# A change to a kernel

A Trainium2 kernel in raw Bass. Each change is traced through the code before it is run; then its result is given, and at the end why.

## The inputs

From the reference program:

~~~python
kernel_name = 'mk_perceiver_d1_seqx_r4_5efe26'
~~~

The reference program's inputs, by name, type and shape:

~~~text
x: float32 [1, 256, 512]
ctx_2048: float32 [1, 4096, 512]
mask_BxS2_bk0: bool [1, 4096]
L0_attn_w_qkv: float32 [512, 1536]
L0_attn_w_out: float32 [512, 512]
L0_attn_q_gain: float32 [16]
L0_ffn_gate_w: float32 [512, 64]
L0_ffn_gate_proj_w: float32 [64, 512, 192]
L0_ffn_up_proj_w: float32 [64, 512, 192]
L0_ffn_down_proj_w: float32 [64, 192, 512]
~~~

## The kernel

This version passes the check below. Parts that the changes do not touch are left out, as marked.

~~~python
import numpy as np
import concourse.bass as bass
from concourse import mybir
from contextlib import ExitStack
F32 = mybir.dt.float32
BF16 = mybir.dt.bfloat16
F32R = mybir.dt.float32r
I32 = mybir.dt.int32
U8 = mybir.dt.uint8
ALU = mybir.AluOpType
ACT = mybir.ActivationFunctionType
AX = mybir.AxisListType
P = 128
TOK, D = 256, 512
TH = TOK // P
DC = D // P
# ... lines 17 to 20 left out
HEADS, HD = 16, 32
HG = 4
EXP_N, TOPK, INTER = 64, 8, 192
TEAM = 4
TEAMS = EXP_N // TEAM
BLK = P // TEAM
RING = 4
LAPS = TEAMS // RING
EARLY = 3
FIXED = EARLY * TEAM
LATE = TEAMS - EARLY
AHEAD = 20000
MAIN_I = P
TAIL_I = INTER - MAIN_I
EPS_LN, EPS_UNIT = 1e-5, 1e-6
# ... lines 36 to 42 stand in the diff
    with es:
        def sb(name, shape, dt=F32):
            return es.enter_context(nc.sbuf_tensor(name, shape, dt))
        def sem(name):
            return es.enter_context(nc.semaphore(name))
        psum = es.enter_context(nc.psum_tensor("psum", [P, 8, 512], F32))
        bank = [psum[:, i, :] for i in range(8)]
        ident = sb("ident", [P, P])
        ident_b = sb("ident_b", [P, P], BF16)
        causal_b = sb("causal_b", [P, 3, P], BF16)
        order_row = sb("order_row", [EXP_N, EXP_N])
        order_col = sb("order_col", [EXP_N, 1])
        turn_row = sb("turn_row", [EXP_N, EXP_N])
        warm = sb("warm", [1, 1])
# ... lines 57 to 66 stand in the diff
        ones_f = sb("ones_f", [P, HD])
        later_b = sb("later_b", [P, TH, TOK], BF16)
        col_i = sb("col_i", [P, 1])
        row8 = sb("row8", [NG, NG])
        x_sb = sb("x_sb", [P, TH, D])
        xn = sb("xn", [P, TH, D])
        xnT = sb("xnT", [P, DC, TOK])
# ... lines 74 to 86 left out
        after = sb("after", [NG, 1])
        before = sb("before", [NG, 1])
        plan = sb("plan", [1, 16], I32)
        any_valid = sb("any_valid", [P, 1])
        GU_W = DC * INTER
        DOWN_AT = 2 * GU_W
        TAIL_AT = DOWN_AT + D
        SLOT_W = TAIL_AT + D // 2
        TEAM_W = TEAM * SLOT_W
        store = sb("store", [P, RING * TEAM_W + 7168])
        def carver(at, end):
            pos = [at]
            def carve(shape, dt=F32):
                n = int(np.prod(shape[1:])) * (4 if dt == F32 else 2) // 4
                assert pos[0] + n <= end, (pos, n, end)
                a = store[:, pos[0]:pos[0] + n]
                pos[0] += n
                if dt != F32:
                    a = a.bitcast(dt)
                names = "abcd"[:len(shape) - 1]
                if len(names) > 1:
                    a = a.rearrange(f"p ({' '.join(names)}) -> p {' '.join(names)}",
                                    **{k: v for k, v in zip(names[:-1], shape[1:])})
                return a
            return carve
        ring = [store[:, r * TEAM_W:(r + 1) * TEAM_W].rearrange("p (e n) -> p e n", e=TEAM) for r in range(RING)]
        LAST = EARLY * TEAM_W
        END = RING * TEAM_W + 7168
        carve = carver(LAST - TEAM_W, LAST)
# ... lines 116 to 118 left out
        carve = carver(LAST, END)
# ... lines 120 to 123 left out
        carve = carver(LAST + DC * 4 * D, END)
# ... lines 125 to 129 left out
        qkT = carve([P, HG, 2 * TOK])
        carve = carver(LAST, LAST + DC * 3 * D)
        s_probs = carve([P, 2, 4, 3 * P])
        s_probsT = carve([P, 3, 4, P])
        y_inv = carve([P, TOK])
        carve = carver(RING * TEAM_W, END)
        xparts = carve([P, TH, 3, DC, P], BF16)
        rest = carve([P, TH, DC, P])
# ... lines 138 to 141 left out
        size = carve([P, 1])
        turn = carve([P, EXP_N])
        chosen_b = carve([P, TH, EXP_N], BF16)
# ... lines 145 to 159 stand in the diff
        hid_twice = hid[:, P:].rearrange("p (r h) -> p r h", h=2)
        hidT = carve([P, 3, P])
        m_run = sb("m_run", [P, TH])
# ... lines 163 to 168 left out
        r_sum = sb("r_sum", [P, TH, 2])
        r_pair = sb("r_pair", [P, TH])
# ... lines 171 to 191 left out
        turns = sb("turns", [1, EXP_N], I32)
        cnt_i = sb("cnt_i", [1, TEAMS], I32)
        radix = sb("radix", [1, TEAMS])
        lane_radix = sb("lane_radix", [1, EXP_N])
# ... lines 196 to 202 stand in the diff
        s_gpc = sem("gpsimd_chain")
        s_dve = sem("dve_chain")
        s_dvl = sem("dve_loop_chain")
# ... lines 206 to 261 left out
        s_rw = sem("router_weights_ready")
# ... lines 263 to 266 left out
        s_tnp = sem("tables_in_turn_order_in_psum")
        s_tn = sem("tables_in_turn_order")
        s_warm = sem("silu_table_in")
        s_htt = sem("tails_of_hid_turned")
# ... lines 271 to 273 left out
        s_xp = sem("third_parts_ready")
        s_trn = sem("turn_table_ready")
        s_lst = sem("turn_lists_in_psum")
        s_cnt = sem("rounds_and_team_words_ready")
        s_pks = sem("packed_counts_ready")
        s_set = sem("presets_ready")
# ... lines 280 to 291 stand in the diff
        s_xg = sem("gathered_in_psum")
        s_xgc = sem("gathered_ready")
        s_w = [sem(f"weights_loaded_{r}") for r in range(RING)]
        s_gu = sem("gate_up_in_psum")
        s_si = sem("silu_ready")
        s_h = sem("hidden_ready")
        s_htp = sem("hiddenT_in_psum")
        s_ht = sem("hiddenT_ready")
        s_y = sem("expert_out_in_psum")
        s_ws = sem("slot_weight_ready")
        s_yh = sem("weighted_out_first_part")
        s_yl = sem("weighted_out_second_part")
# ... lines 304 to 309 left out
        class Chain:
            def __init__(self, eng, s, base=0):
                self.eng, self.s, self.base, self.n = eng, s, base, 0
            def step(self, ins, wait=True):
                self.n += 1
                ins.then_inc(self.s, 1)
                if wait:
                    self.wait()
            def wait(self):
# ... lines 319 to 321 left out
        def _(sp):
# ... lines 323 to 363 left out
            done = sp.alloc_register("sp_done")
            sp.reg_mov(done, 0)
            def reload(q, r):
                sp.reg_add(done, done, (sp.snap(left) & 7) + 1)
                sp.reg_mov(left, sp.snap(left) >> 3)
                team = team_of(word_of(q))
# ... lines 370 to 388 left out
        def rotate(eng, ch, h, src, dst, parts):
            cos = cs_sb[:, h, 0, :].unsqueeze(1).to_broadcast([P, HEADS // 2, HD // 2])
            sin = cs_sb[:, h, 1, :].unsqueeze(1).to_broadcast([P, HEADS // 2, HD // 2])
            pairs, out = (t.rearrange("p (a d) -> p a d", d=2 * HD) for t in (src, dst))
# ... lines 393 to 421 left out
        def _(pool):
# ... lines 423 to 430 left out
            pool.affine_select(out=later_b[:, :, :], in_=later_b[:, :, :], compare_op=ALU.is_gt, fill=0.0,
                               base=0, pattern=[[-P, TH], [1, TOK]], channel_multiplier=-1).then_inc(s_const, 1)
# ... lines 433 to 451 left out
            pairs = turn_row[:, FIXED:EXP_N - TEAM].rearrange("p (m k j) -> p m k j", k=2, j=TEAM)
# ... lines 453 to 457 left out
            pool.iota(slot_no[:, :, :], pattern=[[BLK, TOK // BLK], [1, BLK]], base=1, channel_multiplier=0,
                      allow_small_or_imprecise_dtypes=True).then_inc(s_tables, 1)
            pool.wait_ge(s_small, 32)
            for h in range(TH):
                pool.wait_ge(s_rawq, h + 1)
                if h:
                    pool.wait_ge(s_rotq, h)
                    ch.wait()
                rotate(pool, ch, h, qk_n[:, h, 0:D], qk_n[:, h, 0:D], rotq).then_inc(s_rotq, 1)
            pool.memset(place_T[:, :].bitcast(F32), 0.0).then_inc(s_mt, 1)
            pool.memset(y_parts[:, :, :].bitcast(F32), 0.0).then_inc(s_yl, 1)
            for q in range(TEAMS // 2):
                pool.memset(radix[:, q::TEAMS // 2], float(8 ** q)).then_inc(s_set, 1)
            for j in range(TEAM):
# ... lines 472 to 529 stand in the diff
            for h in range(TH):
                dve.memset(bank[4 + 2 * h], 0.0).then_inc(s_o, 1)
# ... lines 532 to 538 stand in the diff
            dve.tensor_reduce(flag_b[:, :], mask_u8[:, :], AX.X, ALU.max).then_inc(s_flag, 1)
            dve.wait_ge(s_flag, 1)
            ch.step(dve.tensor_copy(flag[:, :], flag_b[:, :]), wait=False)
            ch.step(dve.tensor_scalar(bias8[:, :], mask_u8[:, :], 1.0, BIG, ALU.subtract, ALU.mult))
            dve.wait_ge(s_pos, 1)
            ch.step(dve.tensor_scalar(after[:, :], col_i[0:NG, :], bank[2][0:NG, 1:2], bank[2][0:NG, 0:1], ALU.add, ALU.subtract))
            ch.step(dve.tensor_scalar(before[:, :], bank[2][0:NG, 0:1], after[:, :], flag[:, :], ALU.subtract, ALU.mult))
            dve.tensor_scalar(pick_b[:, :], row8[:, :], after[:, :], before[:, :], ALU.subtract, ALU.is_equal).then_inc(s_pick, 1)
            ch.step(dve.tensor_scalar(pick[:, :], row8[:, :], after[:, :], before[:, :], ALU.subtract, ALU.is_equal), wait=False)
            ch.step(dve.tensor_scalar(any_valid[:, :], bank[2][:, 1:2], 1.0, None, ALU.min), wait=False)
            ch.step(dve.memset(plan[:, :], 0))
            half_n = plan[0:1, 15:16]
            ch.step(dve.tensor_scalar(half_n, bank[2][0:1, 1:2], 1.0, None, ALU.add))
# ... lines 552 to 560 left out
            for half in range(2):
                ch.step(dve.tensor_reduce(side[:, half:half + 1], ident[:, half::2], AX.X, ALU.add), wait=False)
            ch.step(dve.tensor_reduce(lane[:, :], ident[:, :].rearrange("p (e s) -> p e s", e=TEAM), AX.X, ALU.add), wait=False)
            for h in range(TH):
                ch.step(dve.tensor_scalar(tok_b[:, h:h + 1], col_i[:, :], float(h * P), None, ALU.add), wait=False)
            dve.wait_ge(s_plan, 1)
            n = dve.value_load(plan[0:1, 15:16], min_val=1, max_val=NG // 2)
            STEPS = 13
            with dve.Fori(0, n) as i:
                lc = Chain(dve, s_dvl, base=i * STEPS)
                for h in range(TH):
                    dve.wait_ge(s_o, 2 * i + h + 1)
                    dve.scalar_tensor_tensor(o_acc[:, h], o_acc[:, h], alpha[:, h:h + 1], bank[4 + 2 * h],
                                             ALU.mult, ALU.add).then_inc(s_oc, 1)
# ... lines 575 to 581 left out
                def first_max(h):
# ... lines 583 to 585 left out
                    lc.step(dve.tensor_tensor(m_low[:, hs], m_run[:, hs], m_grp[:, 0, hs], ALU.max), wait=False)
                def second_max(h):
# ... lines 588 to 591 left out
                    lc.step(dve.tensor_tensor(m_new[:, hs], m_low[:, hs], m_grp[:, 1, hs], ALU.max))
                    dve.tensor_tensor(m_diff[:, hs], m_run[:, hs], m_new[:, hs], ALU.subtract).then_inc(s_md, 1)
# ... lines 594 to 603 left out
                copy_probsT(1)
                dve.wait_ge(s_md, 2 * i + 2)
# ... lines 606 to 612 stand in the diff
            ch.step(dve.tensor_scalar(o_scale[:, :], o_scale[:, :], any_valid[:, :], None, ALU.mult))
            ch.step(dve.tensor_tensor(a_scale[:, :], alpha[:, :], o_scale[:, :], ALU.mult))
            for h in range(TH):
                ch.step(dve.scalar_tensor_tensor(x_sb[:, h], o_acc[:, h], a_scale[:, h:h + 1], x_sb[:, h],
                                                 ALU.mult, ALU.add), wait=False)
            ch.wait()
            for h in range(TH):
                dve.wait_ge(s_o, 2 * n + h + 1)
                dve.scalar_tensor_tensor(x_sb[:, h], bank[4 + 2 * h], o_scale[:, h:h + 1], x_sb[:, h],
                                         ALU.mult, ALU.add).then_inc(s_x1, 1)
# ... lines 623 to 627 left out
            for h in range(TH):
                dve.wait_ge(s_sq, 2 * h + 2)
                keys = qk_n[:, h, D:2 * D]
                ch.step(rotate(dve, ch, h, bank[3 * h + 1], keys, rotk), wait=False)
# ... lines 632 to 642 left out
                ch.step(dve.tensor_scalar(q_neg[:, h], head_r[:, h, 0:HEADS], -1.0, None, ALU.mult), wait=False)
# ... lines 644 to 657 left out
            for g in range(HG):
# ... lines 659 to 666 left out
                if g + 1 < HG:
                    dve.wait_ge(s_pv, g + 1)
                    ch.step(dve.reciprocal(y_inv, bank[1][:, TOK:2 * TOK]))
                    dve.tensor_tensor(xnT[:, g, :], bank[1][:, 0:TOK], y_inv, ALU.mult).then_inc(s_yn, 1)
            halves = [slice(h * P, (h + 1) * P) for h in range(TH)]
            for h, half in enumerate(halves):
                dve.wait_ge(s_den, h + 1)
                ch.step(dve.reciprocal(y_inv[:, half], bank[2 + h][:, half]), wait=False)
            for h, half in enumerate(halves):
                dve.wait_ge(s_pv, HG + h)
                ch.wait()
# ... lines 678 to 693 left out
            ch.step(dve.tensor_reduce(rsum[:, :], rexp, AX.X, ALU.add))
            ch.step(dve.reciprocal(rsum[:, :], rsum[:, :]))
            dve.tensor_tensor(rw, rexp, rsum[:, :].unsqueeze(2).to_broadcast([P, TH, EXP_N]), ALU.mult).then_inc(s_rw, 1)
# ... lines 697 to 699 left out
            ch.step(dve.tensor_scalar(size_key[0:EXP_N], n_col, float(EXP_N), order_col[:, :], ALU.mult, ALU.add), wait=False)
            ch.step(dve.scalar_tensor_tensor(size_keys[0:EXP_N], n_row, float(EXP_N), order_row[:, :], ALU.mult, ALU.add), wait=False)
            ch.step(dve.tensor_copy(size[0:EXP_N], n_col))
            ch.step(dve.tensor_scalar(larger[0:EXP_N], size_keys[0:EXP_N], size_key[0:EXP_N], None, ALU.is_gt))
            ch.step(dve.tensor_reduce(place[0:EXP_N], larger[0:EXP_N], AX.X, ALU.add))
            dve.tensor_scalar(turn[0:EXP_N], turn_row[:, :], place[0:EXP_N], None, ALU.is_equal).then_inc(s_trn, 1)
            dve.wait_ge(s_rank, 1)
            dve.scalar_tensor_tensor(rank, bank[2][:, 0:TH * EXP_N].rearrange("p (h e) -> p h e", h=TH), 1.0,
                                     chosen_b, ALU.add, ALU.mult).then_inc(s_rk, 1)
# ... lines 709 to 719 stand in the diff
            ch.step(dve.tensor_scalar(cnt_i[:, :], cnt_i[:, :], BLK.bit_length() - 1, None, ALU.arith_shift_right))
# ... lines 721 to 748 stand in the diff
                                      bank[0][:, INTER + MAIN_I:2 * INTER].unsqueeze(2).to_broadcast([P, TAIL_I, 2]),
                                      ALU.mult).then_inc(s_h, 1)
                    dve.wait_ge(s_htp, v + 1)
                    dve.tensor_copy(hidT[:, 0], bank[1][:, 0:P]).then_inc(s_ht, 1)
# ... lines 753 to 766 stand in the diff
            dve.wait_ge(s_mm, 1)
            dve.tensor_copy(x_sb[:, 0], bank[4]).then_inc(s_fin, 1)
        @block.scalar
        def _(act):
# ... lines 771 to 773 left out
            act.activation(half_of_xnT(0), chunks(5), ACT.Copy).then_inc(s_xna, 1)
            act.wait_ge(s_plan, 1)
            n = act.value_load(plan[0:1, 15:16], min_val=1, max_val=NG)
            with act.Fori(0, n) as i:
                def copy_ctxT(j):
                    for c in (0, 2):
                        act.wait_ge(s_t, 2 * DC * i + DC * j + c + 1)
                        act.activation(ctxT[:, j, c], bank[c], ACT.Copy).then_inc(s_ta, 1)
                def exps(h):
                    act.wait_ge(s_nb, 2 * i + h + 1)
                    for j in range(2):
                        act.activation(probs[:, h, j], bank[4 + 2 * h + j], ACT.Exp, bias=nbias[:, h:h + 1], scale=XSCALE,
                                       accum_out=r_sum[:, h, j:j + 1]).then_inc(s_p, 1)
# ... lines 787 to 789 left out
                def copy_probsT(h):
                    act.wait_ge(s_pt, 4 * i + 2 * h + 1)
                    act.activation(probsT[:, h, 0], bank[2 * h].rearrange("p (k t) -> p k t", k=KC), ACT.Copy).then_inc(s_pta, 1)
# ... lines 793 to 801 left out
            act.activation(half_of_xnT(0), chunks(5), ACT.Copy).then_inc(s_xna, 1)
            for h in range(TH):
                act.wait_ge(s_qkv, 2 * h + 1)
                act.activation(qk_n[:, h, 0:D], bank[3 * h], ACT.Copy).then_inc(s_rawq, 1)
# ... lines 806 to 827 left out
            for g in range(HG):
                if g:
                    act.wait_ge(s_pv, g)
                for j in range(2):
                    act.wait_ge(s_spt, 3 * g + j + 1)
                    act.activation(s_probsT[:, j], bank[PT_BANKS[j]].rearrange("p (r t) -> p r t", r=4), ACT.Copy).then_inc(s_spa, 1)
# ... lines 834 to 836 left out
            def first_parts(h):
                act.wait_ge(s_xn, 2 * TH + h + 1)
                act.activation(xparts[:, h, 0], xn[:, h].rearrange("p (q c) -> p c q", c=DC), ACT.Copy).then_inc(s_xp1, 1)
            def second_parts(h):
                act.wait_ge(s_xr1, h + 1)
                act.activation(xparts[:, h, 1], rest[:, h], ACT.Copy).then_inc(s_xp2, 1)
            def copy_xnT(h):
                act.wait_ge(s_xnt, 2 * TH + h + 1)
                act.activation(half_of_xnT(h), chunks(6 + h), ACT.Copy).then_inc(s_xna, 1)
            first_parts(0)
            copy_xnT(0)
            act.activation(x_sb[:, 0], bank[4], ACT.Copy).then_inc(s_x2, 1)
# ... lines 849 to 855 left out
            def copy_gathered():
                act.activation(xs, bank[3].rearrange("p (c s) -> p c s", c=DC), ACT.Copy).then_inc(s_xgc, 1)
            act.wait_ge(s_flp, 2)
# ... lines 859 to 864 stand in the diff
            act.activation(warm[:, :], ntop[0:1, 0:1], ACT.Silu).then_inc(s_warm, 1)
            def rounds_of(q):
                count = act.value_load(rounds[0:1, bass.ds(q, 1)], min_val=1, max_val=TOK // BLK)
                with act.Fori(0, count):
# ... lines 869 to 884 stand in the diff
        @block.tensor
        def _(pe):
# ... lines 887 to 896 left out
            n = pe.value_load(plan[0:1, 15:16], min_val=1, max_val=NG // 2)
            pe.wait_ge(s_xna, 1)
            with pe.Fori(0, n) as i:
# ... lines 900 to 1009 left out
            for g in range(HG):
# ... lines 1011 to 1035 left out
                if g + 1 < HG:
                    weigh(bank[1], values, first_rows + second_rows)
                    weigh(bank[1][:, TOK:], ones, first_rows + second_rows).then_inc(s_pv, 1)
# ... lines 1039 to 1050 left out
                last.then_inc(s_op, 1)
            def keep_clock(b, times):
                for _ in range(times):
# ... lines 1054 to 1071 stand in the diff
                    if stop:
                        last.then_inc(s_mm, 1)
            pe.wait_ge(s_ch, 2)
            for dst, left, right in ((bank[3][0:EXP_N, EXP_N:2 * EXP_N], lambda h: ones_b[:, 0:EXP_N], lambda h: chosen_b[:, h]),
                                     (bank[3][0:EXP_N, 0:1], lambda h: chosen_b[:, h], lambda h: ones_b[:, 0:1])):
                for h in range(TH):
                    last = pe.matmul(dst, left(h), right(h), start=(h == 0), stop=(h == TH - 1))
# ... lines 1079 to 1088 left out
            def gather(chosen_slots):
                for c in range(DC):
                    for k, (part, h) in enumerate((part, h) for part in range(3) for h in range(TH)):
                        last = pe.matmul(bank[3][:, c * P:(c + 1) * P],
                                         xparts[:, h, part, c, :], chosen_slots[:, h * P:(h + 1) * P], start=(k == 0), stop=(k == 3 * TH - 1))
                last.then_inc(s_xg, 1)
            pe.wait_ge(s_rw, 1)
            flip(0)
            pe.wait_ge(s_trn, 1)
            pe.matmul(bank[1][0:1, 0:EXP_N], col_i[0:EXP_N, :], turn[0:EXP_N], start=True, stop=True)
            pe.matmul(bank[1][0:1, EXP_N:2 * EXP_N], size[0:EXP_N], turn[0:EXP_N], start=True, stop=True).then_inc(s_lst, 1)
            pe.wait_ge(s_rk, 1)
            flip(1)
            pe.wait_ge(s_xp, 2)
            pe.wait_ge(s_pk, 1)
            gather(picks)
            def row_numbers(slot):
                for h in range(TH):
                    last = pe.matmul(bank[7][:, 0:1], picks[:, bass.ds(slot * TOK + h * P, P)], tok_b[:, h:h + 1],
# ... lines 1108 to 1186 stand in the diff
            pe.wait_ge(s_yl, pe.snap(step) + 1)
            mix(1, stop=True)
_INS = ['x', 'ctx_2048', 'mask_BxS2_bk0', 'L0_attn_w_qkv', 'L0_attn_w_out', 'L0_attn_q_gain', 'L0_ffn_gate_w',
        'L0_ffn_gate_proj_w', 'L0_ffn_up_proj_w', 'L0_ffn_down_proj_w']
def kernel(**inputs):
# ... lines 1192 to 1197 left out
    for name in _INS:
        a = _np.ascontiguousarray(inputs[name])
        arrays[f"in_{name}_dram"] = a
        args.append(nc.dram_tensor(f"in_{name}_dram", a.shape, _mybir.dt.from_np(a.dtype), kind="ExternalInput").ap())
# ... lines 1202 to 1204 left out
    args.append(nc.dram_tensor("rope_dram", (TOK, 2, HD // 2), _mybir.dt.float32, kind="ExternalInput").ap())
    args.append(nc.dram_tensor("out_0_dram", (1, TOK, D), _mybir.dt.float32, kind="ExternalOutput").ap())
# ... lines 1207 to 1209 left out
~~~

## The check

Each version is built for the chip and then run in the instruction-level simulator with its race detector on. The run must end, and the outputs must be finite and agree with the reference within bounds. A version can fail by a data race, a semaphore race, a deadlock, NaN or inf, wrong values, a read of memory that it has not written, or a refusal by the build. The simulator fills memory that was never written with NaN and refuses most reads of bytes that still belong to an earlier tile. The race detector takes semaphore waits and drains, with what follows from them, as order. Queue order serves between TensorE's matmuls and transposes, except in the row-tile case below; on another engine it does not order a compute instruction's write after an earlier compute instruction's read, whatever the distance. It also counts as data races, when nothing orders them, two engines on one PSUM bank and 32-partition quadrant, reads included; two matmuls from different row tiles of one tiling mode into one bank and quadrant; and two Pool instructions in which different Q7 cores both read or both write the same 16 partitions, the cores being counted from each operand's start partition. A wait on an engine's compute instruction covers its earlier compute instructions. Most reads of SBUF or PSUM bytes last written under another tensor's name are refused, padding included.

## Change 1, to the kernel above

~~~diff
--- before.py
+++ after.py
@@ -36,7 +36,10 @@
 XSCALE = float(1.0 / np.sqrt(np.float32(D)))
 BIG = 1e30
 PICKS = 4
+SPILL = 5
 LOWEST = -3.0e38
+FLOOR = -1e25
+TINY = 1e-30
 def perceiver(nc, x, ctxm, mask, w_qkv, w_out, q_gain, gate_w, gate_proj, up_proj, down_proj,
               rope_cs, out):
     es = ExitStack()
@@ -57,10 +60,11 @@
         side = sb("side", [P, 2])
         lane = sb("lane", [P, TEAM])
         zero = sb("zero", [P, 1])
-        ready = sb("ready", [P, 1])
+        ready = sb("ready", [P, 4])
         tok_b = sb("tok_b", [P, TH], BF16)
-        row_no = sb("row_no", [P, 1], I32)
+        row_no = sb("row_no", [P, 2], I32)
         least = sb("least", [1, TEAMS])
+        total = sb("total", [1, 1], I32)
         x_dram = nc.dram_tensor("x_normed_rows", (TOK, D), F32)
         slot_no = sb("slot_no", [P, TOK // BLK, BLK])
         ones_b = sb("ones_b", [P, P], BF16)
@@ -145,15 +149,15 @@
         rexp = carve([P, TH, EXP_N])
         rw_rank = carve([P, 2, TH, EXP_N])
         rw, rank = rw_rank[:, 0], rw_rank[:, 1]
-        turned = carve([P, 2, TH, EXP_N])
+        turned = carve([P, 2, TH, EXP_N + SPILL * TEAM])
         flipped = carve([P, 2, TH, P])
         picks = carve([P, PICKS * TOK], BF16)
         apart = carve([P, TH, TEAM, BLK])
         w_rest = carve([P, TH, EXP_N])
-        w_early = carve([P, TH, 3, FIXED], BF16)
-        w_late = carve([P, TH, 3, EXP_N], BF16)
+        w_parts = carve([P, TH, 3, EXP_N], BF16)
         w_lanes = carve([P, 3, TEAM])
-        x_rows = carve([P, D])
+        landing = rest.rearrange("p h c q -> p (h c q)")
+        x_rows = store[:, RING * TEAM_W:RING * TEAM_W + D]
         xs = carve([P, DC, P])
         silu = carve([P, INTER])
         hid = carve([P, 2 * P])
@@ -196,7 +200,7 @@
         spare = sb("spare", [1, EXP_N])
         packs = sb("packs", [1, 2], I32)
         team_word = sb("team_word", [1, TEAMS], I32)
-        rounds = sb("rounds", [1, TEAMS], I32)
+        rounds = sb("rounds", [1, TEAMS + SPILL], I32)
         s_x = sem("x_loaded")
         s_mask = sem("mask_loaded")
         s_const = sem("constants_ready")
@@ -280,12 +284,13 @@
         s_rk = sem("rank_table_ready")
         s_ap = sem("rank_less_slot_ready")
         s_pk = sem("pick_written")
-        s_pk1 = sem("second_pick_written")
         s_idp = sem("row_numbers_in_psum")
         s_idx = sem("row_numbers_ready")
+        s_rdy = sem("row_numbers_seen")
         s_xd = sem("normed_rows_stored")
-        s_rdy = sem("row_numbers_seen")
-        s_gat = sem("rows_gathered")
+        s_gat = [sem("rows_gathered_even"), sem("rows_gathered_odd")]
+        s_land = sem("rows_landed")
+        s_row = sem("rows_moved")
         s_wp = sem("weight_parts_ready")
         s_mtp = sem("place_and_weights_in_psum")
         s_mt = sem("place_ready")
@@ -472,58 +477,72 @@
                 pool.memset(lane_radix[:, j::TEAM], float(EXP_N ** j)).then_inc(s_set, 1)
             pool.memset(least[:, 0:1], float(BLK)).then_inc(s_set, 1)
             pool.memset(least[:, 1:], 0.0).then_inc(s_set, 1)
+            pool.memset(rounds[:, TEAMS:], 1).then_inc(s_set, 1)
             ch.step(pool.memset(zero[:, :], 0.0))
+            pool.memset(ready[:, :], 0.0).then_inc(s_row, 2)
             for h in range(TH):
                 pool.wait_ge(s_xp1, h + 1)
                 pool.tensor_tensor(rest[:, h], xn[:, h].rearrange("p (q c) -> p c q", c=DC),
                                    xparts[:, h, 0], ALU.subtract).then_inc(s_xr1, 1)
                 pool.wait_ge(s_xp2, h + 1)
                 pool.tensor_tensor(xparts[:, h, 2], rest[:, h], xparts[:, h, 1], ALU.subtract).then_inc(s_xp, 1)
-            def weight_parts(src, dst, columns):
-                part = w_rest[:, :, 0:columns]
-                zeros = zero[:, :].unsqueeze(2).to_broadcast([P, TH, columns])
-                ch.step(pool.tensor_tensor(dst[:, :, 0], src, zeros, ALU.subtract))
-                ch.step(pool.tensor_tensor(part, src, dst[:, :, 0], ALU.subtract))
-                ch.step(pool.tensor_tensor(dst[:, :, 1], part, zeros, ALU.subtract))
-                pool.tensor_tensor(dst[:, :, 2], part, dst[:, :, 1], ALU.subtract).then_inc(s_wp, 1)
+            ch.step(pool.memset(turned[:, :, :, EXP_N:], 0.0))
+            def fetch(u, b):
+                pool.tensor_tensor(ready[:, b:b + 1], zero[:, :], zero[:, :], ALU.subtract).then_inc(s_rdy, 1)
+                pool.indirect_dma_start(landing[:, b * D:(b + 1) * D], None, x_dram[:, :],
+                                        bass.IndirectOffsetOnAxis(ap=row_no[:, b:b + 1], axis=0)).then_inc(s_gat[b], 16)
+            pool.wait_ge(s_xp, 2)
+            pool.wait_ge(s_xd, 32)
+            pool.wait_ge(s_idx, 1)
+            fetch(1, 1)
             pool.wait_ge(s_tables, 11)
-            pool.wait_ge(s_rw, 1)
-            weight_parts(rw[:, :, 0:FIXED], w_early, FIXED)
-            pool.wait_ge(s_xd, 32)
-            pool.wait_ge(s_rk, 1)
             pool.wait_ge(s_cnt, 1)
-            step = pool.alloc_register("pool_step")
-            pool.reg_mov(step, 1)
-            def differences(ranks, slots):
-                return pool.tensor_tensor(apart, ranks.unsqueeze(3).to_broadcast([P, TH, TEAM, BLK]),
-                                          slots.unsqueeze(1).to_broadcast([P, TH, TEAM, BLK]), ALU.subtract).then_inc(s_ap, 1)
-            def fetch_rows(u):
-                pool.wait_ge(s_idx, u)
-                pool.wait_ge(s_xg, u)
-                pool.tensor_tensor(ready[:, :], zero[:, :], zero[:, :], ALU.subtract).then_inc(s_rdy, 1)
-                pool.indirect_dma_start(x_rows, None, x_dram[:, :], bass.IndirectOffsetOnAxis(ap=row_no[:, :], axis=0)).then_inc(s_gat, 16)
-            def rounds_of(q, ranks, first=0):
+            team, part = pool.alloc_register("pool_team"), pool.alloc_register("pool_part")
+            pool.reg_mov(team, 0)
+            pool.reg_mov(part, 1)
+            wrap = pool.alloc_register("pool_wrap")
+            def next_round():
+                q, r = pool.snap(team, min_val=0, max_val=TEAMS + SPILL - 1), pool.snap(part, min_val=0, max_val=TOK // BLK - 1)
                 count = pool.value_load(rounds[0:1, bass.ds(q, 1)], min_val=1, max_val=TOK // BLK)
-                with pool.Fori(first, count) as r:
-                    u = pool.snap(step)
-                    pool.wait_ge(s_pk, u)
-                    differences(ranks[:, :, bass.ds(q * TEAM, TEAM)], slot_no[:, bass.ds(r, 1), :])
-                    fetch_rows(u)
-                    pool.reg_add(step, step, 1)
-            rounds_of(0, rank, first=1)
-            with pool.Fori(1, EARLY) as q:
-                rounds_of(q, rank)
+                pool.reg_mov(wrap, (r + (TOK // BLK + 1) - count) >> 3)
+                w = pool.snap(wrap, min_val=0, max_val=1)
+                pool.reg_add(team, team, w)
+                pool.reg_mov(part, (r + 1) & (7 - w * 7))
+            def differences(u):
+                q = pool.snap(team, min_val=0, max_val=TEAMS + SPILL - 1)
+                r = pool.snap(part, min_val=0, max_val=TOK // BLK - 1)
+                pool.wait_ge(s_pk, u)
+                ranks = turned[:, 1, :, bass.ds(q * TEAM, TEAM)]
+                pool.tensor_tensor(apart, ranks.unsqueeze(3).to_broadcast([P, TH, TEAM, BLK]),
+                                   slot_no[:, bass.ds(r, 1), :].unsqueeze(1).to_broadcast([P, TH, TEAM, BLK]),
+                                   ALU.subtract).then_inc(s_ap, 1)
+            next_round()
             pool.wait_ge(s_tn, 1)
-            weight_parts(turned[:, 0], w_late, EXP_N)
-            with pool.Fori(EARLY, TEAMS) as q:
-                rounds_of(q, turned[:, 1])
-            final = turned[:, 1, :, EXP_N - TEAM:], slot_no[:, 0:1, :]
-            u = pool.snap(step)
-            pool.wait_ge(s_pk, u)
-            differences(*final)
-            fetch_rows(u)
-            pool.wait_ge(s_pk, u + 1)
-            differences(*final)
+            differences(2)
+            next_round()
+            differences(3)
+            part1 = w_rest
+            zeros = zero[:, :].unsqueeze(2).to_broadcast([P, TH, EXP_N])
+            weights = turned[:, 0, :, 0:EXP_N]
+            ch.step(pool.tensor_tensor(w_parts[:, :, 0], weights, zeros, ALU.subtract))
+            ch.step(pool.tensor_tensor(part1, weights, w_parts[:, :, 0], ALU.subtract))
+            ch.step(pool.tensor_tensor(w_parts[:, :, 1], part1, zeros, ALU.subtract))
+            pool.tensor_tensor(w_parts[:, :, 2], part1, w_parts[:, :, 1], ALU.subtract).then_inc(s_wp, 1)
+            n = pool.value_load(total[0:1, 0:1], min_val=TEAMS + 1, max_val=TEAMS * TOK // BLK)
+            pairs = pool.alloc_register("pool_pairs")
+            pool.reg_mov(pairs, (n + 1) >> 1)
+            with pool.Fori(0, pool.snap(pairs, min_val=1, max_val=TEAMS * TOK // BLK)) as i:
+                for b in range(2):
+                    u = i * 2 + (2 + b)
+                    pool.wait_ge(s_idx, u)
+                    pool.wait_ge(s_row, u)
+                    fetch(u, b)
+                    pool.wait_ge(s_gat[1 - b], i * 16 + 16)
+                    pool.tensor_tensor(ready[:, 2 + b:3 + b], zero[:, :], zero[:, :], ALU.subtract).then_inc(s_land, 1)
+                    next_round()
+                    differences(u + 2)
+            pool.wait_ge(s_gat[1], pool.snap(pairs) * 16 + 16)
+            pool.tensor_tensor(ready[:, 2:3], zero[:, :], zero[:, :], ALU.subtract).then_inc(s_land, 1)
         @block.vector
         def _(dve):
             ch = Chain(dve, s_dve)
@@ -532,7 +551,7 @@
             ch.step(dve.memset(o_acc, 0.0), wait=False)
             ch.step(dve.memset(alpha[:, :], 0.0), wait=False)
             ch.step(dve.memset(l_run[:, :], 0.0), wait=False)
-            ch.step(dve.memset(m_run[:, :], LOWEST), wait=False)
+            ch.step(dve.memset(m_run[:, :], FLOOR), wait=False)
             dve.wait_ge(s_const, 4)
             ch.step(dve.tensor_copy(col_b[:, :], col_i[0:EXP_N, :]), wait=False)
             dve.wait_ge(s_mask, 16)
@@ -606,7 +625,7 @@
                 lc.step(dve.tensor_copy(m_run[:, :], m_new[:, :]), wait=False)
                 dve.wait_ge(s_al, 2 * i + 2)
                 lc.step(dve.tensor_tensor(l_old[:, :], l_run[:, :], alpha[:, :], ALU.mult), wait=False)
-                lc.step(dve.tensor_tensor(r_pair[:, :], r_sum[:, :, 0], r_sum[:, :, 1], ALU.add))
+                lc.step(dve.scalar_tensor_tensor(r_pair[:, :], r_sum[:, :, 0], TINY, r_sum[:, :, 1], ALU.max, ALU.add))
                 lc.step(dve.tensor_tensor(l_run[:, :], l_old[:, :], r_pair[:, :], ALU.add))
                 lc.step(dve.reciprocal(o_scale[:, :], l_run[:, :]))
                 assert lc.n == STEPS, lc.n
@@ -709,11 +728,11 @@
             dve.wait_ge(s_rk, 1)
             def pick_of(slot):
                 return picks[:, slot * TOK:(slot + 1) * TOK].rearrange("p (h e s) -> p h e s", h=TH, e=TEAM)
-            for u, done in ((0, s_pk), (1, s_pk1)):
+            for u in range(2):
                 dve.tensor_tensor(pick_of(u), rank[:, :, 0:TEAM].unsqueeze(3).to_broadcast([P, TH, TEAM, BLK]),
-                                  slot_no[:, u:u + 1, :].unsqueeze(1).to_broadcast([P, TH, TEAM, BLK]), ALU.is_equal).then_inc(done, 1)
+                                  slot_no[:, u:u + 1, :].unsqueeze(1).to_broadcast([P, TH, TEAM, BLK]), ALU.is_equal).then_inc(s_pk, 1)
             dve.wait_ge(s_lst, 1)
-            dve.wait_ge(s_set, TEAMS // 2 + TEAM + 2)
+            dve.wait_ge(s_set, TEAMS // 2 + TEAM + 3)
             lists = bank[1][0:1, 0:2 * EXP_N]
             ch.step(dve.tensor_reduce(cnt_i[:, :], lists[:, EXP_N:].rearrange("p (q e) -> p q e", e=TEAM), AX.X, ALU.max))
             ch.step(dve.scalar_tensor_tensor(cnt_i[:, :], cnt_i[:, :], -1.0, least[:, :], ALU.add, ALU.max))
@@ -721,28 +740,29 @@
             ch.step(dve.tensor_tensor(spare[:, 0:TEAMS], cnt_i[:, :], radix[:, :], ALU.mult))
             with nc.allow_low_precision(reason="whole numbers below 2**24"):
                 dve.tensor_reduce(packs[:, :], spare[:, 0:TEAMS].rearrange("p (w q) -> p w q", w=2), AX.X, ALU.add).then_inc(s_pks, 1)
-                dve.tensor_scalar(rounds[:, :], cnt_i[:, :], 1.0, None, ALU.add).then_inc(s_cnt, 1)
+                ch.step(dve.tensor_scalar(rounds[:, 0:TEAMS], cnt_i[:, :], 1.0, None, ALU.add))
+                dve.tensor_reduce(total[:, :], rounds[:, 0:TEAMS], AX.X, ALU.add).then_inc(s_cnt, 1)
                 dve.wait_ge(s_pks, 1)
                 ch.step(dve.tensor_tensor(spare[:, :], lists[:, 0:EXP_N], lane_radix[:, :], ALU.mult))
                 dve.tensor_reduce(team_word[:, :], spare[:, :].rearrange("p (q e) -> p q e", e=TEAM), AX.X, ALU.add).then_inc(s_cnt, 1)
-            def write_pick(slot):
+            def write_pick(slot, u):
+                dve.wait_ge(s_ap, u - 1)
                 dve.tensor_scalar(picks[:, bass.ds(slot * TOK, TOK)], apart.rearrange("p h e s -> p (h e s)"), 0.0, None,
                                   ALU.is_equal).then_inc(s_pk, 1)
-            def write_rows():
-                dve.tensor_copy(row_no[:, :], bank[7][:, 0:1]).then_inc(s_idx, 1)
-            dve.wait_ge(s_idp, 1)
-            write_rows()
+            def write_rows(column, u):
+                dve.wait_ge(s_idp, u)
+                dve.tensor_copy(row_no[:, bass.ds(column, 1)], bank[7][:, 0:1]).then_inc(s_idx, 1)
+            write_rows(1, 1)
             dve.wait_ge(s_cnt, 1)
-            dve.wait_ge(s_ap, 1)
-            write_pick(1)
+            write_pick(2, 2)
+            write_pick(3, 3)
+            write_rows(0, 2)
             step = dve.alloc_register("dve_step")
             dve.reg_mov(step, 0)
             with dve.Fori(0, TEAMS) as q:
                 count = dve.value_load(rounds[0:1, bass.ds(q, 1)], min_val=1, max_val=TOK // BLK)
                 with dve.Fori(0, count):
                     v = dve.snap(step)
-                    dve.wait_ge(s_ap, v + 2)
-                    write_pick((v + 2) & (PICKS - 1))
                     dve.wait_ge(s_si, v + 1)
                     dve.tensor_tensor(hid[:, 0:MAIN_I], silu[:, 0:MAIN_I], bank[0][:, INTER:INTER + MAIN_I], ALU.mult)
                     dve.tensor_tensor(hid_twice, silu[:, MAIN_I:].unsqueeze(2).to_broadcast([P, TAIL_I, 2]),
@@ -753,14 +773,15 @@
                     for half in range(2):
                         last = dve.tensor_scalar(hidT[:, 1 + half], bank[1][:, P:2 * P], side[:, half:half + 1], None, ALU.mult)
                     last.then_inc(s_htt, 1)
-                    dve.wait_ge(s_idp, v + 2)
-                    write_rows()
+                    dve.wait_ge(s_land, v + 1)
+                    write_rows((v + 1) & 1, v + 3)
                     dve.wait_ge(s_mtp, v + 1)
                     lc = Chain(dve, s_dvw, base=v)
                     lc.step(dve.tensor_tensor(w_lanes, bank[2][:, TOK:TOK + 3 * TEAM].rearrange("p (n e) -> p n e", n=3),
                                               lane[:, :].unsqueeze(1).to_broadcast([P, 3, TEAM]), ALU.mult))
                     dve.tensor_reduce(w_slot[:, :], w_lanes.rearrange("p n e -> p (n e)"), AX.X, ALU.add).then_inc(s_ws, 1)
                     dve.tensor_scalar(place_T[:, :], bank[2][:, 0:TOK], 0.0, None, ALU.not_equal).then_inc(s_mt, 1)
+                    write_pick(v & (PICKS - 1), v + 4)
                     dve.wait_ge(s_yh, v + 1)
                     dve.scalar_tensor_tensor(y_parts[:, 1], bank[6], w_slot[:, :], y_parts[:, 0], ALU.mult, ALU.subtract).then_inc(s_yl, 1)
                     dve.reg_add(step, step, 1)
@@ -859,6 +880,8 @@
             act.activation(flipped[0:EXP_N], bank[7][0:EXP_N, :].rearrange("p (a h t) -> p a h t", a=2, h=TH), ACT.Copy).then_inc(s_flc, 1)
             act.wait_ge(s_xg, 1)
             copy_gathered()
+            act.wait_ge(s_tnp, 1)
+            act.activation(turned[:, :, :, 0:EXP_N], bank[6][:, 0:4 * EXP_N].rearrange("p (a h e) -> p a h e", a=2, h=TH), ACT.Copy).then_inc(s_tn, 1)
             act.wait_ge(s_cnt, 1)
             step = act.alloc_register("act_step")
             act.reg_mov(step, 0)
@@ -869,16 +892,15 @@
                     v = act.snap(step)
                     act.wait_ge(s_gu, v + 1)
                     act.activation(silu, bank[0][:, 0:INTER], ACT.Silu).then_inc(s_si, 1)
+                    act.wait_ge(s_land, v + 1)
+                    act.activation(x_rows, landing[:, bass.ds(((v + 1) & 1) * D, D)], ACT.Copy).then_inc(s_row, 1)
                     act.wait_ge(s_xg, v + 2)
                     copy_gathered()
                     act.wait_ge(s_y, v + 1)
                     act.wait_ge(s_ws, v + 1)
                     act.activation(y_parts[:, 0], bank[6], ACT.Copy, scale=w_slot[:, :]).then_inc(s_yh, 1)
                     act.reg_add(step, step, 1)
-            rounds_of(0)
-            act.wait_ge(s_tnp, 1)
-            act.activation(turned, bank[7][:, 0:4 * EXP_N].rearrange("p (a h e) -> p a h e", a=2, h=TH), ACT.Copy).then_inc(s_tn, 1)
-            with act.Fori(1, TEAMS) as q:
+            with act.Fori(0, TEAMS) as q:
                 rounds_of(q)
             act.wait_ge(s_mm, 2)
             act.activation(x_sb[:, 1], bank[5], ACT.Copy).then_inc(s_fin2, 1)
@@ -1054,18 +1076,19 @@
                     pe.matmul(bank[b], later_b[:, 0, 0:P], later_b.rearrange("p h t -> p (h t)"), start=True, stop=True)
             pe.wait_ge(s_gw, 16)
             for h in range(TH):
+                keep_clock(3, 3)
                 pe.wait_ge(s_xn, 2 * TH + h + 1)
                 transpose_half(pe, 6 + h, h)
+                keep_clock(3, 3)
                 pe.wait_ge(s_xna, TH + h + 1)
                 for c in range(DC):
                     last = pe.matmul(bank[h][:, 0:EXP_N], xnT[:, c, h * P:(h + 1) * P], gate_sb[:, c, :],
                                      start=(c == 0), stop=(c == DC - 1))
                 last.then_inc(s_lg, 1)
-                if h == 0:
-                    keep_clock(3, 4)
             pe.wait_ge(s_x2, 2)
             for h in range(TH):
                 residual(h)
+            keep_clock(3, 3)
             def mix(part, stop=False):
                 for h in range(TH):
                     last = pe.matmul(bank[4 + h], place_T[:, h * P:(h + 1) * P], y_parts[:, part], start=False, stop=stop)
@@ -1108,79 +1131,81 @@
                                      start=(h == 0), stop=(h == TH - 1))
                 last.then_inc(s_idp, 1)
             pe.wait_ge(s_flc, 1)
-            pe.wait_ge(s_pk1, 1)
+            pe.wait_ge(s_pk, 2)
             row_numbers(1)
-            pe.wait_ge(s_wp, 1)
+            for a in range(2):
+                for h in range(TH):
+                    at = (a * TH + h) * EXP_N
+                    last = pe.matmul(bank[6][:, at:at + EXP_N], flipped[0:EXP_N, a, h], turn[0:EXP_N], start=True, stop=True)
+            last.then_inc(s_tnp, 1)
             pe.wait_ge(s_pks, 1)
             def counts_word(w):
                 return pe.value_load(packs[0:1, w:w + 1], min_val=0, max_val=8 ** (TEAMS // 2) - 1)
-            packed = [counts_word(0)]
+            packed = [counts_word(0), counts_word(1)]
             team_count = pe.alloc_register("pe_team_count")
             step = pe.alloc_register("pe_step")
             pe.reg_mov(step, 0)
-            def team_rounds(q, r, loads):
+            def team_rounds(q, r, loads, first=0):
                 word, at = divmod(q, TEAMS // 2)
                 pe.reg_mov(team_count, ((packed[word] >> (3 * at)) & 7) + 1)
                 count = pe.snap(team_count, min_val=1, max_val=TOK // BLK)
                 pe.wait_ge(s_w[r], 16 * 4 * TEAM * loads)
-                with pe.Fori(0, count):
-                    v = pe.snap(step)
-                    pe.wait_ge(s_xgc, v + 1)
-                    for c in range(DC):
-                        for e in range(TEAM):
-                            quarter = slice(e * BLK, (e + 1) * BLK)
-                            w = ring[r][:, e, 0:DOWN_AT].rearrange("p (g c n) -> p g c n", g=2, c=DC)
-                            last = pe.matmul(bank[0][quarter, 0:2 * INTER], xs[:, c, quarter], w[:, :, c, :],
-                                             start=(c == 0), stop=(c == DC - 1))
-                    last.then_inc(s_gu, 1)
-                    pe.wait_ge(s_yl, v + 1)
-                    pe.wait_ge(s_mt, v + 1)
-                    mix(0)
-                    mix(1)
-                    weights = w_early[:, :, :, q * TEAM:(q + 1) * TEAM] if q < EARLY else w_late[:, :, :, q * TEAM:(q + 1) * TEAM]
-                    pe.wait_ge(s_pk, v + 1)
-                    for h in range(TH):
-                        pe.matmul(bank[2][:, h * P:(h + 1) * P], picks[:, bass.ds((v & (PICKS - 1)) * TOK + h * P, P)], ident_b[:, :],
-                                  start=True, stop=True)
-                    for h in range(TH):
-                        last = pe.matmul(bank[2][:, TOK:TOK + 3 * TEAM], picks[:, bass.ds((v & (PICKS - 1)) * TOK + h * P, P)],
-                                         weights[:, h], start=(h == 0), stop=(h == TH - 1))
-                    last.then_inc(s_mtp, 1)
-                    pe.wait_ge(s_h, v + 1)
-                    for k in range(2):
-                        last = pe.transpose(bank[1][:, k * P:(k + 1) * P], hid[:, k * P:(k + 1) * P], ident[:, :])
-                    last.then_inc(s_htp, 1)
-                    pe.wait_ge(s_gat, (v + 1) * 16)
-                    for c in range(DC):
-                        last = pe.transpose(bank[3][:, c * P:(c + 1) * P], x_rows[:, bass.ds((v & 1) * 0 + c, P, step=DC)], ident[:, :])
-                    last.then_inc(s_xg, 1)
-                    pe.wait_ge(s_pk, v + 3)
-                    pe.wait_ge(s_idx, v + 1)
-                    if q == 1:
-                        pe.wait_ge(s_tn, 1)
-                    row_numbers((v + 2) & (PICKS - 1))
-                    pe.wait_ge(s_ht, v + 1)
-                    for k, (cols, at) in enumerate(((slice(0, D), DOWN_AT), (slice(0, D // 2), TAIL_AT), (slice(D // 2, D), TAIL_AT))):
-                        if k == 1:
-                            pe.wait_ge(s_htt, v + 1)
-                        for e in range(TEAM):
-                            quarter = slice(e * BLK, (e + 1) * BLK)
-                            last = pe.matmul(bank[6][quarter, cols], hidT[:, k, quarter],
-                                             ring[r][:, e, at:at + cols.stop - cols.start], start=(k == 0), stop=(k == 2))
-                    last.then_inc(s_y, 1)
+                with pe.Fori(first, count):
+                    one_round(q, r, pe.snap(step))
                     pe.reg_add(step, step, 1)
-            team_rounds(0, 0, 1)
-            packed.append(counts_word(1))
-            pe.wait_ge(s_idx, pe.snap(step) + 1)
-            for a in range(2):
+            def one_round(q, r, v, first=False):
+                pe.wait_ge(s_xgc, v + 1)
+                for c in range(DC):
+                    for e in range(TEAM):
+                        quarter = slice(e * BLK, (e + 1) * BLK)
+                        w = ring[r][:, e, 0:DOWN_AT].rearrange("p (g c n) -> p g c n", g=2, c=DC)
+                        last = pe.matmul(bank[0][quarter, 0:2 * INTER], xs[:, c, quarter], w[:, :, c, :],
+                                         start=(c == 0), stop=(c == DC - 1))
+                last.then_inc(s_gu, 1)
+                if first:
+                    pe.wait_ge(s_pk, 3)
+                    pe.wait_ge(s_idx, 1)
+                    row_numbers(2)
+                pe.wait_ge(s_pk, v + 4)
+                pe.wait_ge(s_idx, v + 2)
+                row_numbers((v + 3) & (PICKS - 1))
+                pe.wait_ge(s_yl, v + 1)
+                pe.wait_ge(s_mt, v + 1)
+                mix(0)
+                mix(1)
+                pe.wait_ge(s_h, v + 1)
+                for k in range(2):
+                    last = pe.transpose(bank[1][:, k * P:(k + 1) * P], hid[:, k * P:(k + 1) * P], ident[:, :])
+                last.then_inc(s_htp, 1)
+                if first:
+                    pe.wait_ge(s_wp, 1)
+                    pe.wait_ge(s_tn, 1)
+                slot = (v & (PICKS - 1)) * TOK
                 for h in range(TH):
-                    at = (a * TH + h) * EXP_N
-                    last = pe.matmul(bank[7][:, at:at + EXP_N], flipped[0:EXP_N, a, h], turn[0:EXP_N], start=True, stop=True)
-            last.then_inc(s_tnp, 1)
-            for q in range(1, TEAMS):
-                if q == EARLY:
-                    pe.wait_ge(s_wp, 2)
-                team_rounds(q, q % RING, q // RING + 1)
+                    pe.matmul(bank[2][:, h * P:(h + 1) * P], picks[:, bass.ds(slot + h * P, P)], ident_b[:, :],
+                              start=True, stop=True)
+                for h in range(TH):
+                    last = pe.matmul(bank[2][:, TOK:TOK + 3 * TEAM], picks[:, bass.ds(slot + h * P, P)],
+                                     w_parts[:, h, :, q * TEAM:(q + 1) * TEAM], start=(h == 0), stop=(h == TH - 1))
+                last.then_inc(s_mtp, 1)
+                pe.wait_ge(s_ht, v + 1)
+                for k, (cols, at) in enumerate(((slice(0, D), DOWN_AT), (slice(0, D // 2), TAIL_AT), (slice(D // 2, D), TAIL_AT))):
+                    if k == 1:
+                        pe.wait_ge(s_row, v + 3)
+                        for c in range(DC):
+                            last = pe.transpose(bank[3][:, c * P:(c + 1) * P], x_rows[:, c::DC], ident[:, :])
+                        last.then_inc(s_xg, 1)
+                        pe.wait_ge(s_htt, v + 1)
+                    for e in range(TEAM):
+                        quarter = slice(e * BLK, (e + 1) * BLK)
+                        last = pe.matmul(bank[6][quarter, cols], hidT[:, k, quarter],
+                                         ring[r][:, e, at:at + cols.stop - cols.start], start=(k == 0), stop=(k == 2))
+                last.then_inc(s_y, 1)
+            pe.wait_ge(s_w[0], 16 * 4 * TEAM)
+            one_round(0, 0, 0, first=True)
+            pe.reg_add(step, step, 1)
+            for q in range(TEAMS):
+                team_rounds(q, q % RING, q // RING + 1, first=int(q == 0))
             pe.wait_ge(s_yh, pe.snap(step))
             pe.wait_ge(s_mt, pe.snap(step) + 1)
             mix(0)
~~~

### Trace

1. Hunks in order.
- Constants SPILL=5, FLOOR, TINY.
- `ready` becomes [P,4], `row_no` [P,2]; new `total`; `rounds` gains 5 columns.
- Carves: `turned` gains 20 columns; `w_parts` replaces w_early/w_late; `landing` is a view of `rest`; `x_rows` moves to `store[:, RING*TEAM_W : +D]`.
- Semaphores: s_pk1 goes; s_gat splits in two; s_land and s_row are new.
- Pool: memset of `rounds[:, TEAMS:]` on s_set; `ready` memset adds 2 to s_row; fetch/differences pipeline over `pairs` trips.
- DVE: FLOOR, TINY max; both picks on s_pk; s_set count +3; `total`; write_pick and write_rows moved.
- ACT: the `turned` copy moves earlier and reads bank 6; new copy landing→x_rows.
- PE: extra keep_clock into bank 3; turn matmuls into bank 6; one_round reordered.

2. Aliases. xparts is the first carve at RING*TEAM_W, so x_rows covers its first 512 words. ACT writes x_rows after s_gu≥1, which is posted by matmuls issued after `gather(picks)`; matmuls complete in program order, so the xparts reads are over. `landing` (1024 words, two halves of D) is `rest`: its last readers are Pool's third-part op and ACT's second_parts. `pool.wait_ge(s_xp, 2)` precedes fetch(1,1), and s_xp follows s_xp2. Everything is the tensor `store`, so no name changes.

3. Space. turned +80 words, w_early −36, x_rows −512: the carve shrinks.

4. Pool start: s_xp 2, s_xd 32, s_idx 1, fetch(1,1) into landing half 1 (s_gat[1]=16). Then s_cnt 1, next_round, s_tn 1, differences(2) after s_pk≥2, differences(3) after s_pk≥3, weight parts, s_wp=1. s_tn comes from ACT after s_tnp, which PE posts after row_numbers(1), with no dependence on Pool work that comes after Pool's wait for s_tn. DVE: picks 0,1 (s_pk=2), write_rows(1,1), write_pick(2,2) waits s_ap 1, write_pick(3,3) waits s_ap 2, write_rows(0,2) waits s_idp 2. PE posts s_idp 2 in round 0 after s_pk 3. No cycle at the start.

5. Pool loop: step u=2i+2+b waits s_idx≥u and s_row≥u, fetches half b=u&1, waits for fetch u−1 (`s_gat[1-b] ≥ 16i+16`: u=2 wants odd fetch 1, 16; u=3 wants even fetch 2, 16; u=4 wants odd fetch 3, 32), posts s_land=u−1, then differences(u+2) after s_pk≥u+2.
ACT round v reads half (v+1)&1 after s_land≥v+1, which is fetch v+1; s_row becomes v+3. Fetch u overwrites the half copied in round u−3, which set s_row=u. The wait matches. Pool waits on each s_gat value before the next DMA on that semaphore is issued.

6. row_no. Round v writes column (v+1)&1 with rows v+3 after s_land≥v+1, so fetch v+1, the last reader of that column, has completed. Fetch u reads column u&1 after s_idx≥u. Bank 7: row_numbers for v+3 waits s_idx≥v+2, the previous DVE read. The first row_numbers(1) follows s_flc.

7. picks and apart. Round v writes slot v&3 (round v+4) after s_mtp v+1, covering PE's bank 2 reads of that slot; row_numbers of that slot came earlier on PE. s_ap numbering: differences(k) posts k−1; write_pick(u) waits u−1. differences(k) waits s_pk≥k, the write of pick k−1, the last reader of `apart`. Both directions are ordered.

8. Tail counts, N rounds, pairs=(N+1)>>1. Final values: s_idx=N+2, s_row=N+2, s_pk=N+4. Largest u is 2·pairs+1: N+1 for even N, N+2 for odd N; both are reachable. differences(N+4) for odd N waits s_pk N+4, posted in round N−1, which needs s_ap N+2 from differences(N+3) at u=N+1, already done. DVE needs s_land≥N; Pool supplies u−1=N at u=N+1, requiring s_idx N+1 (round N−2) and s_row N+1 (round N−2). PE's last round waits s_pk N+3 (DVE round N−2) and s_row N+2 (ACT round N−1). In general s_land v+1 needs s_idx v+2 and s_row v+2 from round v−1, and Pool must first pass differences(v+3), which waits s_pk v+3 from round v−1. Acyclic.

9. Round walk. State starts at (0,1). wrap=(r+9−count)>>3 is 1 when r=count−1. `least[0]=32` gives cnt≥1, so team 0 has count≥2 and round 1 is (0,1). After the loop's last step the state is round 2·pairs+3, at most N+4. Round N is team 16, so N+4 is team 20 = TEAMS+SPILL−1, in bounds for `rounds` and for columns 80..83 of `turned`. Spill ranks are 0 and slot_no starts at 1, so those picks are empty and row 0 is fetched. Rounds 0 and 1 use `rank[:, :, 0:TEAM]`; the FIXED teams are taken to keep their turn, with the turn_row lines left out.

10. `ready` writes on Pool: does anything order repeated writes? Initial memset, then fetch(1,1) writes column 1. Between them Pool waits on s_xp≥2, its own later instruction, which covers the memset. Column b in fetch(u) was last written at fetch(u−2); the wait s_row≥u or s_idx≥u follows s_land u−2 (round u−3's ACT copy), a later Pool instruction than fetch(u−2)'s. For u=3, s_idx 3 follows s_land 1. Column 2+b at step u was last written at step u−2 (s_land u−3); s_idx≥u follows s_land≥u−2, later. The final write to column 2 follows step u=2·pairs, covered by s_idx≥u+1 needing s_land u−1. Ordered.

11. Spill columns of `turned`: `ch.step(memset)` waits on itself before differences reads them. Could those carve bytes still be in use by attention carves over the same region? The memset follows s_xp1/s_xp2, at the stage where xparts and rest are already written there; the `turned` bytes overlap at most attention buffers finished before xn's last norm. Those carve lines are left out.

12. Bank 6. The turn matmuls overwrite it after transpose_half into bank 6 was copied (s_xna wait). ACT reads it; PE round 0 waits s_tn before the down matmuls. Later rounds: bank 6 readers of round v−1 are covered by s_yl v+1, which follows s_yh. Bank 2: s_mt v+1 covers DVE's reads. Bank 3: transposes follow s_xgc v+1; s_xg v+1 frees x_rows for ACT: its write in round v follows s_xg v+1 from its own earlier wait. ACT's xs overwrite follows s_xg v+2, after the gate matmuls.

13. keep_clock(3,3) now comes first, before `s_xn`. Bank 3 last held denominators (`bank[2+h]`), read by DVE before the values that feed the output projection (s_op), on which PE must wait earlier; those waits lie in omitted lines 1039–1050. residual(h) uses omitted code; mix uses banks 4, 5 only.

14. s_set wait 8+4+3=15 matches the fifteen memsets and orders the spill `rounds`. s_cnt 1 now comes from `total`, after the chained `rounds` write. FLOOR lies above the −1e30 mask bias, so masked groups give exp 0 and TINY keeps the reciprocal finite.

15. No fault is shown. The riskiest new access is ACT's x_rows write over xparts and the refill of `landing`, closed by s_gu and `pool.wait_ge(s_row, u)`; residual risk lies in the early keep_clock and register use. The forecast is a pass.

Verdict before the run: it passes the check (chance of passing: 62 in 100).

### Result

The version passed the check. It also gave the right result on a Trainium2 chip.

## Why change 1 passed

A near version failed with a data race:

~~~text
RaceCondition: Single-core race (core 0)
WRITE(row_no) without proper synchronization with prior op READ(row_no) that updates rows_gathered_odd to 16, but this WRITE only waited on rows_gathered_odd >= 0.
Prior Instruction I-1544 :  PL DMACopy out=[dt.float32@store_set+38912:[[44032, 128], [1, 512]]] in=[dt.float32@x_normed_rows_set:[[512, 256], [1, 512]], dt.int32@row_no_set+1:[[2, 128], [1, 1]], R[Pool_last_index_1542]] queue=qPoolDynamic mode=Copy oob_is_err=True cce_op=AluOpType.bypass single_packet=False ant_dge_precooked=False  update:S[rows_gathered_odd]+=16 update:S[row_numbers_taken]++1
[cut]
~~~

From that version to this one (the hunks that bear on the fault; 4 others are left out):

~~~diff
--- before.py
+++ after.py
@@ -286,5 +288,4 @@
         s_idx = sem("row_numbers_ready")
         s_rdy = sem("row_numbers_seen")
-        s_des = sem("row_numbers_taken")
         s_xd = sem("normed_rows_stored")
         s_gat = [sem("rows_gathered_even"), sem("rows_gathered_odd")]
@@ -488,7 +489,7 @@
             ch.step(pool.memset(turned[:, :, :, EXP_N:], 0.0))
             def fetch(u, b):
-                pool.tensor_tensor(ready[:, :], zero[:, :], zero[:, :], ALU.subtract).then_inc(s_rdy, 1)
+                pool.tensor_tensor(ready[:, b:b + 1], zero[:, :], zero[:, :], ALU.subtract).then_inc(s_rdy, 1)
                 pool.indirect_dma_start(landing[:, b * D:(b + 1) * D], None, x_dram[:, :],
-                                        bass.IndirectOffsetOnAxis(ap=row_no[:, b:b + 1], axis=0), engine_sem=s_des).then_inc(s_gat[b], 16)
+                                        bass.IndirectOffsetOnAxis(ap=row_no[:, b:b + 1], axis=0)).then_inc(s_gat[b], 16)
             pool.wait_ge(s_xp, 2)
             pool.wait_ge(s_xd, 32)
@@ -538,9 +539,9 @@
                     fetch(u, b)
                     pool.wait_ge(s_gat[1 - b], i * 16 + 16)
-                    pool.tensor_tensor(ready[:, :], zero[:, :], zero[:, :], ALU.subtract).then_inc(s_land, 1)
+                    pool.tensor_tensor(ready[:, 2 + b:3 + b], zero[:, :], zero[:, :], ALU.subtract).then_inc(s_land, 1)
                     next_round()
                     differences(u + 2)
             pool.wait_ge(s_gat[1], pool.snap(pairs) * 16 + 16)
-            pool.tensor_tensor(ready[:, :], zero[:, :], zero[:, :], ALU.subtract).then_inc(s_land, 1)
+            pool.tensor_tensor(ready[:, 2:3], zero[:, :], zero[:, :], ALU.subtract).then_inc(s_land, 1)
         @block.vector
         def _(dve):
@@ -763,6 +764,4 @@
                 with dve.Fori(0, count):
                     v = dve.snap(step)
-                    dve.wait_ge(s_des, v + 1)
-                    write_rows((v + 1) & 1, v + 3)
                     dve.wait_ge(s_si, v + 1)
                     dve.tensor_tensor(hid[:, 0:MAIN_I], silu[:, 0:MAIN_I], bank[0][:, INTER:INTER + MAIN_I], ALU.mult)
@@ -775,4 +774,6 @@
                         last = dve.tensor_scalar(hidT[:, 1 + half], bank[1][:, P:2 * P], side[:, half:half + 1], None, ALU.mult)
                     last.then_inc(s_htt, 1)
+                    dve.wait_ge(s_land, v + 1)
+                    write_rows((v + 1) & 1, v + 3)
                     dve.wait_ge(s_mtp, v + 1)
                     lc = Chain(dve, s_dvw, base=v)
~~~

The exposed place is the two-column `row_no` buffer. In round v, `write_rows((v + 1) & 1, v + 3)` overwrites the column that the indirect DMA of fetch v+1 read as its offsets. The line that keeps it right is `dve.wait_ge(s_land, v + 1)`. Pool posts that count only after `pool.wait_ge(s_gat[1 - b], i * 16 + 16)`, the full completion count of that fetch. For v=0, s_land 1 follows `s_gat[1]` reaching 16 from `fetch(1, 1)`, which read column 1.

The near version waited on `s_des` (`row_numbers_taken`), attached to the DMA with `engine_sem=s_des`. The message names the pair: a write of `row_no` after I-1544's read of `row_no_set+1`, which "updates rows_gathered_odd to 16", while the write had only waited on `rows_gathered_odd >= 0`. The 16 matches `fetch(1, 1)`, so the write is likely round 0's.

The rule comes from the message: a DMA's read of its index column is ordered through its completion semaphore. The Trainium skill, DMA: Bandwidth & Descriptors, likewise gives the full completion count as the ordering an author has. It does not say when offsets are read, so whether the near version does harm on a chip is not shown here.

The trace in hindsight. Step 6 decided it: round v rewrites column (v+1)&1 only after s_land≥v+1, which follows completion of fetch v+1. That is the pair the near version broke. Step 8 has one miscount: DVE round r brings `s_pk` to r+5, so the count v+3 that differences(v+3) waits for comes from round v−2, not round v−1. That is an earlier round, so the waits stay acyclic. Steps 9, 11 and 13 rested on left-out lines: the turn of the FIXED teams, the attention carves under `turned`, and the waits before the early `keep_clock(3, 3)`. The run settles them for the test's inputs: no race was reported, and the values agreed with the reference in the simulator and on the chip.

To carry over. When an index tile read by an indirect DMA is rewritten in a pipeline, trace the rewrite's wait back to that DMA's completion semaphore at its full multiple of 16, directly or through a relay instruction that waited on it. The checker did not accept the `engine_sem` increment as covering that read.
